# A change to a kernel

A Trainium2 kernel in Tile. Each change is traced through the code before it is run; then its result is given, and at the end why.

## The inputs

From the reference program:

~~~python
kernel_name = 'mk_adj_resnorm_d4_adj_256_2de995'
~~~

The reference program's inputs, by name, type and shape:

~~~text
x: float32 [3327, 256]
adj: int32 [3327, 3327]
L0_gnn_W_src_w: float32 [256, 256]
L0_gnn_W_src_b: float32 [256]
L0_gnn_W_tgt_w: float32 [256, 256]
L0_gnn_W_tgt_b: float32 [256]
L0_gnn_a_w: float32 [256]
L1_gnn_W: float32 [256, 256]
L1_gnn_a: float32 [512]
L2_gnn_W_fc: float32 [256, 256]
L2_gnn_b_fc: float32 [256]
L2_gnn_w_att: float32 [512]
L2_gnn_b_att: float32 []
L3_gnn_t: float32 []
L3_gnn_W1: float32 [4, 256, 64]
L3_gnn_a1: float32 [4, 128]
L3_gnn_W2: float32 [4, 256, 64]
L3_gnn_a2: float32 [4, 128]
~~~

## The kernel

This version passes the check below. Parts that the changes do not touch are left out, as marked.

~~~python
from contextlib import ExitStack
import concourse.bass as bass
import concourse.tile as tile
from concourse import mybir
from concourse.masks import make_identity
from concourse._compat import with_exitstack
F32 = mybir.dt.float32
BF16 = mybir.dt.bfloat16
I32 = mybir.dt.int32
U32 = mybir.dt.uint32
U16 = mybir.dt.uint16
AF = mybir.ActivationFunctionType
ALU = mybir.AluOpType
AX = mybir.AxisListType
PSUM = bass.MemoryType.PSUM
DRAM = bass.MemoryType.DRAM
P = 128
BANK = 512
SLOPE = 0.2
EPS = 1e-5
BIG = 1e30
KMAX = 56
FIRST = 3
BASE = 4096
SETS = (4, 7, 9, 6)
LEVELS = {
    4: (56, 37, 33, 29),
    6: (56, 39, 35, 33, 30, 27),
    7: (56, 39, 36, 34, 32, 29, 27),
    9: (56, 40, 37, 35, 33, 32, 30, 28, 26),
}
FAR = 1e6
ROW = 260
# ... lines 34 to 39 stand in the diff
    tc: tile.TileContext,
    x: bass.AP,
    x_t: bass.AP,
    adj: bass.AP,
    adj_t: bass.AP,
    w_src_t: bass.AP,
    b_src: bass.AP,
    w_tgt_t: bass.AP,
    b_tgt: bass.AP,
    a_w: bass.AP,
    l1_w_t: bass.AP,
    l1_a: bass.AP,
    l2_w: bass.AP,
    l2_b: bass.AP,
    l2_att: bass.AP,
    l2_batt: bass.AP,
    l3_w1: bass.AP,
    l3_a1: bass.AP,
    l3_w2: bass.AP,
    l3_a2: bass.AP,
    out: bass.AP,
):
    nc = tc.nc
    n, dim = x.shape
    nt = -(-n // P)
    kc = dim // P
    heads = l3_w1.shape[0]
    hd = l3_w1.shape[2]
    assert dim == kc * P and heads * hd == dim
    def rows_of(it):
        return min(P, n - it * P)
    ctx.enter_context(nc.allow_non_contiguous_dma(reason="biases as columns, weights by heads"))
    const = ctx.enter_context(tc.tile_pool(name="const", bufs=1))
    nodes = ctx.enter_context(tc.tile_pool(name="nodes", bufs=1))
    small = ctx.enter_context(tc.tile_pool(name="small", bufs=4))
    dram = ctx.enter_context(tc.tile_pool(name="dram", bufs=1, space=DRAM))
    ident = const.tile([P, P], F32, name="ident")
    make_identity(nc, ident)
    minus_half = const.tile([P, 1], F32, name="minus_half")
    nc.vector.memset(minus_half, -0.5)
    h = [nodes.tile([P, dim], F32, name=f"h{it}") for it in range(nt)]
    at_d = dram.tile([nt * P, n], BF16, name="at_d")
    assert n <= BASE
    table_d = dram.tile([n + 1, ROW], F32, name="table_d")
    EARLY = sum(SETS[:-1])
    w1 = const.tile([P, kc, dim + 2], F32, name="w1")
    feats_d = dram.tile([EARLY * P, dim + 2], F32, name="feats_d")
    rate1_d, *rate3_d = [
        [
            dram.tile([nh * (nt // 4 + (b < nt % 4)), P], F32, name=f"rate{x}{b}_d")
# ... lines 90 to 103 left out
    def load_row(work, src, name, tag=None):
        size = src.shape[0]
        if tag is None:
            t = work.tile([P, size], F32, tag="row_" + name, name=name, bufs=1)
        else:
            t = work.tile([P, size], F32, tag=tag, name=name, bufs=4)
        nc.sync.dma_start(
            t, bass.AP(tensor=src.tensor, offset=src.offset, ap=[[0, P], [1, size]])
# ... lines 112 to 117 left out
    def dots(work, dst, weight, row, nh):
        for c in range(kc):
            t = work.tile([P, dim], F32, tag="spread", name="dots", bufs=4)
            nc.vector.tensor_mul(t, weight[:, c, :dim], row)
            nc.vector.tensor_reduce(
                dst[:, c, :], t.rearrange("p (h d) -> p h d", h=nh), axis=AX.X, op=ALU.add
            )
    def attend(it, prob, proj, pool, psum, acc, col, width, copies):
        pn = rows_of(it)
        for g, j0 in enumerate(range(0, nt, 4)):
# ... lines 128 to 137 left out
            if whole < len(js):
                parts.append((rows_of(js[-1]), whole, whole + 1))
            for w, lo, hi in parts:
                if copies[g % len(copies)] == "v":
                    nc.vector.tensor_copy(pt[:w, lo:hi, :pn], ptp[:w, lo:hi, :pn])
                else:
                    nc.scalar.copy(pt[:w, lo:hi, :pn], ptp[:w, lo:hi, :pn])
# ... lines 145 to 185 left out
        for s, it in enumerate(block):
# ... lines 187 to 200 left out
        for s, it in enumerate(block):
# ... lines 202 to 209 left out
    def sparse0(lost):
        GROUP, TURNS, LEAD, SPREAD = 4, 22, 8, 8
        starts = [sum(SETS[:s]) for s in range(len(SETS))]
        with ExitStack() as s0:
            const0 = s0.enter_context(tc.tile_pool(name="s_const", bufs=1))
            io0 = s0.enter_context(tc.tile_pool(name="s_io", bufs=2))
            gath = s0.enter_context(tc.tile_pool(name="gath", bufs=1))
            ps0 = s0.enter_context(tc.tile_pool(name="s_ps", bufs=2, space=PSUM))
# ... lines 218 to 238 left out
            for c in range(kc):
                t = io0.tile([P, dim], F32, tag="minus", name="dots0")
                nc.vector.tensor_mul(t, w_tgt[:, c, :dim], a_row)
                nc.vector.tensor_reduce(w_tgt[:, c, dim : dim + 1], t, axis=AX.X, op=ALU.add)
# ... lines 243 to 249 left out
            nc.scalar.copy(a_ps[:, dim : dim + 1], ones[:, :1])
# ... lines 251 to 256 left out
            code = const0.tile([65, BANK], BF16, name="code")
            nc.vector.memset(code, 0.0)
            nc.vector.memset(code[64:65, :], 1.0)
            for row, pattern in ((0, [[16, BANK // 16], [0, 16]]), (32, [[0, BANK // 16], [1, 16]])):
                digit = io0.tile([P, PIECE], I32, tag="adj_i", name="digit", bufs=3)
                nc.gpsimd.iota(digit[:33, :BANK], pattern=pattern, base=0, channel_multiplier=0)
                nc.vector.tensor_copy(code[row : row + 1, :], digit[row : row + 1, :BANK])
            leads = const0.tile([65, len(banks_n), P], BF16, name="leads")
            nc.vector.memset(leads, 1.0)
            for b, (lo, _) in enumerate(banks_n):
                nc.vector.memset(leads[64:65, b, :], float(lo))
            upto = const0.tile([P, P], F32, name="upto")
            digit = io0.tile([P, PIECE], I32, tag="adj_i", name="digit", bufs=3)
            nc.gpsimd.iota(digit[:, :P], pattern=[[1, P]], base=0, channel_multiplier=0)
            nc.vector.tensor_copy(upto, digit[:, :P])
            own_i = const0.tile([P, nt], U32, name="own_i")
            for s, size in enumerate(SETS):
                nc.gpsimd.iota(
                    own_i[:, starts[s] : starts[s] + size], pattern=[[P, size]], base=0,
                    channel_multiplier=1,
                )
            marks = const0.tile([P, nt, 2], F32, name="own_marks")
            nc.vector.tensor_copy(marks[:, :, 0], own_i)
            minus_own = const0.tile([P, nt], F32, name="minus_own")
            nc.vector.tensor_scalar_mul(minus_own, own_i, -1.0)
            diag_i = const0.tile([P, nt], I32, name="diag_i")
            nc.vector.memset(diag_i, 0)
            for lo, hi in ((0, n // P), (n // P, nt)):
                if lo < hi:
                    nc.scalar.dma_start(
                        diag_i[: min(P, n - lo * P), lo:hi],
                        bass.AP(
                            tensor=adj.tensor, offset=adj.offset + lo * P * (n + 1),
                            ap=[[n + 1, min(P, n - lo * P)], [P * (n + 1), hi - lo]],
                        ),
                    )
            nc.vector.tensor_copy(marks[:, :, 1], diag_i)
            counts = const0.tile([P, nt, len(pieces) + 2], F32, name="counts")
            nc.vector.memset(counts, 0.0)
            nc.vector.tensor_scalar(
                counts[:, :, len(pieces)], marks[:, :, 1], -1.0, -float(KMAX),
                op0=ALU.mult, op1=ALU.add,
            )
            x_t_p = x_t.rearrange("(c p) n -> p c n", p=P)
# ... lines 301 to 307 stand in the diff
                s = max(s for s in range(len(SETS)) if starts[s] <= it)
                at0 = (it - starts[s]) * P
                return own_d[s][at0 : at0 + P, :]
            def columns_of(it):
                pn = rows_of(it)
                xt = io0.tile([P, kc, P], F32, tag="xt", name="xt", bufs=4)
                nc.sync.dma_start(xt[:, :, :pn], x_t_p[:, :, it * P : it * P + pn])
                return xt, pn
            def project(p, xt, pn, weight, bias=None):
                for k in range(kc):
                    nc.tensor.matmul(
                        p[:pn, : weight.shape[2]], xt[:, k, :pn], weight[:, k, :],
                        start=(k == 0), stop=(k == kc - 1 and bias is None),
                    )
                if bias is not None:
                    nc.tensor.matmul(
                        p[:pn, : weight.shape[2]], ones[:1, :pn], bias, start=False, stop=True
                    )
            def targets(it):
                xt, pn = columns_of(it)
                row = io0.tile([P, ROW], F32, tag="row", name="row", bufs=3)
                if pn < P:
                    nc.vector.memset(row, 0.0)
                pt = ps0.tile([P, BANK], F32, tag="acc", name="pt")
                project(pt, xt, pn, w_tgt, bt_row)
# ... lines 333 to 339 stand in the diff
                yield
                pss = ps0.tile([P, BANK], F32, tag="v", name="pss", bufs=3)
                project(pss, xt, pn, w_src, bs_row)
                yield
                minus = io0.tile([P, dim + 1], F32, tag="minus", name="minus")
                if pn < P:
                    nc.vector.memset(minus, 0.0)
                    nc.scalar.dma_start(own_rows(it)[pn:, AT_X : AT_X + dim], minus[pn:, :dim])
                nc.scalar.mul(minus[:pn], pss[:pn, : dim + 1], -1.0)
# ... lines 349 to 355 stand in the diff
                dram.tile([size * P, dim], F32, name=f"sums{s}_d") for s, size in enumerate(SETS)
            ]
            def chunks_of(w):
                if w == BANK:
                    half = BANK // 2
                    return [
                        lambda v, lo=lo: v.rearrange("p (x i) -> p x i", x=2)[
                            :, :, lo : min(half, lo + 52)
                        ]
                        for lo in range(0, half, 52)
                    ]
                count = -(-w // 104)
                ends = [w * c // count for c in range(count + 1)]
                return [lambda v, lo=lo, hi=hi: v[:, lo:hi] for lo, hi in zip(ends, ends[1:])]
            chunks = [chunks_of(hi - lo) for lo, hi in banks_n]
            len_c = sum(map(len, chunks))
            placed = {}
            listed = {}
            def steps_of(s):
                return SETS[s] * (len(banks_n) + 2) + 8
            def neighbours(s):
                size = SETS[s]
                keys = io0.tile([P, max(SETS)], F32, tag="keys", name="keys")
                ranks = io0.tile([P, max(SETS)], F32, tag="ranks", name="ranks")
                ranks_i = io0.tile([P, max(SETS)], U32, tag="ranks_i", name="ranks_i")
                key_rows = io0.tile([P, max(SETS) * P], F32, tag="key_rows", name="key_rows", bufs=1)
                payloads, loaded, cast, filled, cands, founds = [], {}, {}, {}, {}, {}
                of_rows = {}
                all_pieces = [(t, p) for t in range(size) for p in range(len(pieces))]
                units = [(t, b) for t in range(size) for b in range(len(banks_n))]
                def load(t, p):
                    lo, hi = pieces[p]
                    it, pn = starts[s] + t, rows_of(starts[s] + t)
                    adj_i = loaded[t, p] = io0.tile(
                        [P, PIECE], I32, tag="adj_i", name="adj_i", bufs=3
                    )
                    copy_rows(
                        nc.sync, adj_i[:pn, : hi - lo], adj[it * P : it * P + pn, lo:hi]
                    )
                def convert(t, p):
                    lo, hi = pieces[p]
                    it, pn = starts[s] + t, rows_of(starts[s] + t)
                    adj_b = cast[t, p] = io0.tile(
                        [P, PIECE], BF16, tag="adj_b", name="adj_b", bufs=3
                    )
                    if pn < P:
                        nc.vector.memset(adj_b, 0.0)
                    nc.scalar.activation(
                        adj_b[:pn, : hi - lo], loaded.pop((t, p))[:pn, : hi - lo], AF.Copy,
                        accum_out=counts[:pn, it, p : p + 1],
                    )
                def fill(t, b):
                    lo, hi = banks_n[b]
                    w, at0 = hi - lo, lo % PIECE
                    adj_b = cast[t, lo // PIECE]
                    v = filled[t, b] = ps0.tile([P, BANK], F32, tag="v", name="v", bufs=3)
                    nc.tensor.matmul(v[:, :w], leads[:, b, :], code[:, :w], start=True, stop=False)
                    own0 = (starts[s] + t) * P
                    own = lo <= own0 < hi
                    nc.tensor.matmul(
                        v[:, :w], raised, adj_b[:, at0 : at0 + w], start=False, stop=not own
                    )
                    if own:
                        wo = min(P, hi - own0)
                        nc.tensor.matmul(
                            v[:, own0 - lo : own0 - lo + wo], raised, minus_one[:, :wo],
                            start=False, stop=True,
                        )
                def scan(t, b):
                    if b == 0:
                        cands[t] = io0.tile([P, 8 + 8 * len_c], F32, tag="cand", name="cand")
                    spread = cands[t][:, 8:].rearrange("p (f c) -> p c f", f=8)
                    v, w = filled.pop((t, b)), banks_n[b][1] - banks_n[b][0]
                    c0 = sum(map(len, chunks[:b]))
                    for c, view in enumerate(chunks[b]):
                        nc.vector.max(spread[:, c0 + c, :], view(v[:, :w]))
                def sort(t):
                    cand = cands.pop(t)
                    few = cand[:, : 8 + FIRST * len_c]
                    nc.vector.max(cand[:, :8], cand[:, 8 + FIRST * len_c :])
                    found = founds[t] = io0.tile([P, KMAX], F32, tag="found", name="found")
                    for r in range(0, KMAX, 8):
                        nc.vector.max(found[:, r : r + 8], few)
                        if r + 8 < KMAX:
                            nc.vector.match_replace(
                                out=few, in_to_replace=found[:, r : r + 8], in_values=few,
                                imm_value=0.0,
                            )
# ... lines 444 to 450 stand in the diff
                    )
                    nc.scalar.copy(payload[:, KMAX:], marks[:, it, :])
                    payloads.append(payload)
                    junk = io0.tile([P, KMAX], F32, tag="junk_f", name="junk")
                    missing = counts[:, it, len(pieces) + 1 :]
                    nc.vector.tensor_scalar(
# ... lines 457 to 462 stand in the diff
                        keys[:, t : t + 1], counts[:, it, len(pieces) + 1 :], AF.Identity,
                        bias=minus_own[:, it : it + 1], scale=-4096.0,
                    )
                    key_diag = io0.tile([P, P], F32, tag="key_diag", name="key_diag")
                    nc.scalar.activation(key_diag, ident, AF.Copy, scale=keys[:, t : t + 1])
                    return key_diag
                def spread_key(t, key_diag):
                    row = ps0.tile([P, BANK], F32, tag="v", name="key_row", bufs=3)
                    nc.tensor.matmul(row[:, :P], ones, key_diag, start=True, stop=True)
                    return row
                def keep_key(t, row):
                    nc.scalar.copy(key_rows[:, t * P : (t + 1) * P], row[:, :P])
                turning = {}
                def turn_key(t, stage):
                    if t < 0 or t >= size:
                        return
                    if stage == 0:
                        turning[t] = key(t)
                    elif stage == 1:
                        turning[t] = spread_key(t, turning[t])
                    else:
                        keep_key(t, turning.pop(t))
                for k in all_pieces[:3]:
                    load(*k)
                convert(*all_pieces[0])
                for g in range(-2, len(units)):
                    if g + 2 < len(units):
                        t, b = units[g + 2]
                        if b % 2 == 0:
                            at = all_pieces.index((t, b // 2))
                            if at + 1 < len(all_pieces):
                                convert(*all_pieces[at + 1])
                            if at + 3 < len(all_pieces):
                                load(*all_pieces[at + 3])
                        fill(t, b)
                    if g >= 0:
                        t, b = units[g]
                        scan(t, b)
                        if b == 0:
                            of_rows[t] = sources(starts[s] + t)
                            next(of_rows[t])
                        if b in (3, 5):
                            next(of_rows[t])
# ... lines 506 to 513 left out
                for stage in range(3):
                    yield
                    turn_key(size - 1, stage)
                yield
                yield
                for t in range(size):
                    junk = io0.tile([P, max(SETS) * P], U16, tag="junk_r", name="junk2", bufs=1)
                    nc.vector.tensor_scalar(
                        junk[:, : size * P], key_rows[:, : size * P], keys[:, t : t + 1], 0.0,
                        op0=ALU.is_gt, op1=ALU.add, accum_out=ranks[:, t : t + 1],
                    )
                nc.vector.tensor_copy(ranks_i[:, :size], ranks[:, :size])
                placed[s] = ranks_i, payloads
                if s == 0:
                    permute(size, ranks, ranks_i, payloads)
                yield
            def permute(size, ranks, ranks_i, payloads):
                at = io0.tile([P, 2, max(SETS)], F32, tag="places", name="places", bufs=1)
                tile_i, tile_f, row_f = ranks_i[:, :size], at[:, 0, :size], at[:, 1, :size]
                nc.vector.tensor_scalar(
                    tile_i, tile_i, 7, None, op0=ALU.logical_shift_right
                )
                nc.vector.tensor_copy(tile_f, tile_i)
                nc.vector.scalar_tensor_tensor(
                    row_f, tile_f, -float(P), ranks[:, :size], op0=ALU.mult, op1=ALU.add
                )
                cols = size * (KMAX + 2)
                assert cols <= BANK and n >= P
                sorted_ps = ps0.tile([P, BANK], F32, tag="v", name="sorted", bufs=3)
                for t in range(size):
                    unit = io0.tile([P, P], F32, tag="key_diag", name="unit")
                    nc.vector.tensor_scalar(
                        unit, upto, row_f[:, t : t + 1], None, op0=ALU.is_equal
                    )
                    pick = io0.tile([P, max(SETS)], F32, tag="keys", name="pick")
                    nc.vector.tensor_scalar(
                        pick[:, :size], upto[:, :size], tile_f[:, t : t + 1], None, op0=ALU.is_equal
                    )
                    moving = io0.tile(
                        [P, size, KMAX + 2], F32, tag="moving", name="moving"
                    )
                    nc.vector.tensor_tensor(
                        moving, payloads[t][:, None, :].to_broadcast([P, size, KMAX + 2]),
                        pick[:, :size, None].to_broadcast([P, size, KMAX + 2]), op=ALU.mult,
                    )
                    nc.tensor.matmul(
                        sorted_ps[:, :cols], unit, moving.rearrange("p t k -> p (t k)"),
                        start=(t == 0), stop=(t == size - 1),
                    )
                lst = io0.tile([P, max(SETS), KMAX + 2], U32, tag="lst", name="lst")
                nc.vector.tensor_copy(
# ... lines 565 to 583 stand in the diff
                nc.vector.tensor_scalar(
                    pen[:, : SETS[s]], listed[s][:, : SETS[s], KMAX + 1], 0.0, -FAR,
                    op0=ALU.is_equal, op1=ALU.mult,
                )
            tiles = [(s, t) for s, size in enumerate(SETS) for t in range(size)]
            places = {key: LEVELS[SETS[key[0]]][key[1]] for key in tiles}
            def cuts_of(kt):
                ends = list(range(0, kt, GROUP)) + [kt]
                if kt % GROUP == 1:
                    ends[-2] -= 1
                return list(zip(ends, ends[1:]))
            parts = [(key, k0, k1) for key in tiles for k0, k1 in cuts_of(places[key])]
            SHIFT = (12 - len(parts)) % TURNS
            held = {}
            between = []
# ... lines 599 to 605 stand in the diff
                )
            def gather(q):
                (s, t), k0, k1 = parts[q]
                if (s, t) not in held:
                    gather_own(s, t)
                entry = held[s, t]
                g = gath.tile([P, GROUP, ROW], F32, tag=f"g{(q + SHIFT) % TURNS}", name="g")
                for k in range(k0, k1):
                    nc.gpsimd.indirect_dma_start(
                        out=g[:, k - k0, :], out_offset=None, in_=table_d[:, :],
                        in_offset=bass.IndirectOffsetOnAxis(
                            ap=entry["lst"][:, k : k + 1], axis=0
                        ),
                    )
                    if k % 2 and between:
                        between.pop(0)()
                entry["g"][k0] = g
            def lay_out(s, t):
                entry, kt = held[s, t], places[s, t]
                minus = entry["minus"] = ps0.tile([P, BANK], F32, tag="minus", name="minus_ps")
                nc.scalar.copy(minus[:, : dim + 1], entry["own"][:, : dim + 1])
                if kt < KMAX:
                    at = nt + starts[s] + t
                    nc.scalar.copy(lost[:, at : at + 1], entry["lst"][:, kt : kt + 1])
            def largest(y, rows, minus_src, m):
                nc.vector.tensor_tensor(
                    y, rows, minus_src[:, None, :].to_broadcast([P, m, dim + 1]), op=ALU.max
                )
            def weighted(y, sc):
                nc.vector.scalar_tensor_tensor(
                    y, y, 1.0, a_ps[:, : dim + 1], op0=ALU.mult, op1=ALU.mult, accum_out=sc
                )
            def score(q):
                (s, t), k0, k1 = parts[q]
                entry, kt, m = held[s, t], places[s, t], k1 - k0
                own, g, minus_src = entry["own"], entry["g"][k0], entry["minus"][:, : dim + 1]
                if k0 == 0:
                    entry["sc"] = io0.tile([P, KMAX + 1], F32, tag="sc", name="sc", bufs=3)
                    y_own = io0.tile([P, 1, dim + 1], F32, tag="y_own", name="y_own", bufs=1)
                    largest(y_own, own[:, None, AT_TGT : AT_TGT + dim + 1], minus_src, 1)
                sc = entry["sc"]
                y = io0.tile([P, GROUP, dim + 1], F32, tag="y0", name="y0")
                largest(y[:, :m, :], g[:, :m, : dim + 1], minus_src, m)
                if k0 == 0:
# ... lines 650 to 656 left out
            def weights(s, t):
                entry = held[s, t]
                kt, sc = places[s, t], entry["sc"]
                top = io0.tile([P, 1], F32, tag="top", name="top")
                nc.vector.tensor_reduce(
                    top, sc[:, : kt + 1], axis=AX.X, op=ALU.max, negate=True
                )
                total = entry["total"] = io0.tile([P, 1], F32, tag="total", name="total", bufs=3)
                w = entry["w"] = io0.tile([P, KMAX + 1], F32, tag="w0", name="w0", bufs=3)
# ... lines 666 to 668 left out
            def combine(s, t, i):
                entry = held[s, t]
                kt, w = places[s, t], entry["w"]
                k0, k1 = cuts_of(kt)[i]
                g = entry["g"][k0]
# ... lines 674 to 677 left out
                if i == 0:
                    entry["acc"] = ps0.tile([P, 2, dim], F32, tag="acc", name="acc0")
                    own_row = entry["own"][:, AT_TGT : AT_TGT + dim]
# ... lines 681 to 683 left out
                acc, m = entry["acc"], k1 - k0
# ... lines 685 to 694 left out
            def add_input(s, t):
                entry = held[s, t]
                inv = io0.tile([P, 1], F32, tag="inv0", name="inv0")
                nc.vector.reciprocal(inv, entry["total"])
                y = entry["y"] = io0.tile([P, dim], F32, tag="hs", name="hs")
                nc.vector.scalar_tensor_tensor(
                    y, entry["acc"][:, 0, :], inv, entry["own"][:, AT_X : AT_X + dim],
                    op0=ALU.mult, op1=ALU.add,
                )
                nc.vector.scalar_tensor_tensor(
                    y, entry["acc"][:, 1, :], inv, y, op0=ALU.mult, op1=ALU.add
                )
            def put_back(s, t):
                entry = held.pop((s, t))
                nc.gpsimd.indirect_dma_start(
                    out=sums_d[s][:, :],
                    out_offset=bass.IndirectOffsetOnAxis(
                        ap=entry["lst"][:, KMAX : KMAX + 1], axis=0
                    ),
                    in_=entry["y"][:, :], in_offset=None,
# ... lines 715 to 721 left out
            def finish_sums(s):
                for _ in settle(s):
                    pass
            def settle(s):
# ... lines 726 to 737 left out
                size = SETS[s]
                nc.vector.tensor_scalar(rstd[:, :size], mv[:, :size, 1], EPS, None, op0=ALU.add)
# ... lines 740 to 757 left out
            def load_next():
                nc.sync.dma_start(w1[:, :, :dim], l1_w_t.rearrange("(c p) f -> p c f", p=P))
                for v in (l1_a[dim:], l1_a[:dim]):
                    t = io0.tile([P, dim], F32, tag="minus", name="row1")
                    nc.sync.dma_start(
                        t, bass.AP(tensor=v.tensor, offset=v.offset, ap=[[0, P], [1, dim]])
                    )
                    rows1.append(t)
            def early_bank():
                return ps0.tile([P, BANK], F32, tag="v", name="early", bufs=3)
            def dots_next(x):
                for c in range(kc):
                    t = io0.tile([P, dim], F32, tag="hs", name="dots1")
                    nc.vector.tensor_mul(t, w1[:, c, :dim], rows1[x])
                    nc.vector.tensor_reduce(
                        w1[:, c, dim + x : dim + x + 1], t, axis=AX.X, op=ALU.add
                    )
            def turn_next(it):
# ... lines 776 to 781 left out
                nc.scalar.copy(ht, bank[:, : kc * P].rearrange("p (k i) -> p k i", k=kc))
            def project_next(it):
                ht, p = turned1.pop(it), early_bank()[:, : dim + 2]
                project(p, ht, P, w1)
                f = io0.tile([P, ROW], F32, tag="row", name="feat1", bufs=3)
                last = p[:, dim : dim + 1]
                nc.scalar.activation(f[:, dim : dim + 1], last, AF.Exp)
                nc.scalar.activation(f[:, dim + 1 : dim + 2], last, AF.Exp, scale=SLOPE - 1.0)
                nc.scalar.activation(
                    columns1[:, it : it + 1], p[:, dim + 1 :], AF.Exp, scale=1.0 - SLOPE
                )
                nc.scalar.activation(f[:, :dim], p[:, :dim], AF.Copy, scale=f[:, dim : dim + 1])
                at0 = it * P
                nc.sync.dma_start(feats_d[at0 : at0 + P, :], f[:, : dim + 2])
                for b, block in enumerate(blocks):
                    if it == block[-1]:
                        m, t = early_bank()[:, :P], len(block)
                        nc.tensor.matmul(
                            m[:t], columns1[:, block[0] : block[0] + t], ident, start=True,
                            stop=True,
                        )
                        row = io0.tile([P, P], F32, tag="key_diag", name="rate_rows1")
                        nc.scalar.copy(row[:t], m[:t])
                        nc.sync.dma_start(rate1_d[b][:, :], row[:t])
            none = io0.tile([1, ROW], F32, tag="row", name="none", bufs=3)
            nc.vector.memset(none, 0.0)
            nc.vector.memset(none[:, dim : dim + 1], -FAR)
            nc.scalar.dma_start(table_d[0:1, :], none)
            first = neighbours(0)
            for it in range(nt):
                for _ in targets(it):
                    pass
                next(first, None)
                next(first, None)
            for _ in first:
                pass
            ends, begins = {}, {}
            for q, (key, k0, k1) in enumerate(parts):
                if k1 == places[key]:
                    ends[q] = key
                if k0 == 0 and key[1] == 0:
                    begins[key[0]] = q
            due = {}
            def at_step(q, what, *args):
                due.setdefault(q, []).append(lambda: what(*args))
            def once_placed(q, what, *args):
                due_gathers.setdefault(q, []).append(lambda: what(*args))
            due_gathers = {}
            for q, (key, k0, _) in enumerate(parts):
# ... lines 831 to 839 stand in the diff
                for i in range(count):
                    at_step(q + 1 + i * SPREAD // max(count, SPREAD), combine, *key, i)
                at_step(q + 10, add_input, *key)
                at_step(q + 13, between.append, lambda key=key: put_back(*key))
                if key[1] == SETS[key[0]] - 1 and key[0] < len(SETS) - 1:
                    at_step(q + 21, take, key[0])
                    at_step(q + 27, finish_sums, key[0])
                    at_step(q + 33, finish_root, key[0])
                    at_step(q + 37, finish, key[0])
            at = begins[len(SETS) - 1]
            at_step(at - 12, load_next)
            at_step(at - 6, dots_next, 0)
            at_step(at - 4, dots_next, 1)
            for s in range(len(SETS) - 1):
                for it in range(starts[s], starts[s] + SETS[s]):
                    at_step(at, turn_next, it)
                    at_step(at + 2, project_next, it)
                    at += 2
                if s == len(SETS) - 3:
                    at = max(at, begins[len(SETS) - 1] + 38)
            for s in range(1, len(SETS)):
                lo, hi = starts[s] * P, min(n, (starts[s] + SETS[s]) * P)
                copy_rows(nc.sync, own_d[s][: hi - lo, AT_X : AT_X + dim], x[lo:hi, :])
# ... lines 863 to 871 stand in the diff
                owed[at] = steps
            for q in range(LEAD):
                gather(q)
            done = 0
            for q in range(len(parts)):
                left = [(d, c) for d, c in owed.items() if d >= q]
                goal = max((-(-(c - done) // (d - q + 1)) for d, c in left), default=0)
                for _ in range(goal):
                    while next(ahead[0], ahead) is ahead:
                        ahead.pop(0)
                    done += 1
                for what in due.pop(q, []):
                    what()
                if q + LEAD < len(parts):
                    for what in due_gathers.pop(q + LEAD, []):
                        what()
                    gather(q + LEAD)
                score(q)
                if q in ends:
                    weights(*ends[q])
            for q in sorted(due):
                for what in due[q]:
                    what()
                while between:
                    between.pop(0)()
            assert not between
            nc.vector.tensor_reduce(lost[:, :nt], counts, axis=AX.X, op=ALU.add)
            def last_group():
                s = len(SETS) - 1
                take(s)
                for _ in range(4):
                    yield
                yield from settle(s)
                finish_root(s)
                yield
                for lo in range(0, SETS[s], 6):
                    finish(s, lo, lo + 6)
                    yield
            return last_group()
    def dense0():
        with ExitStack() as l0:
            work = l0.enter_context(tc.tile_pool(name="work0", bufs=2))
            proj0 = l0.enter_context(tc.tile_pool(name="proj0", bufs=1))
# ... lines 915 to 917 left out
            io0 = l0.enter_context(tc.tile_pool(name="io0", bufs=2))
            relus = l0.enter_context(tc.tile_pool(name="relus", bufs=8))
            ps_sc = l0.enter_context(tc.tile_pool(name="ps_sc", bufs=2, space=PSUM))
            ps0 = l0.enter_context(tc.tile_pool(name="ps0", bufs=1, space=PSUM))
# ... lines 922 to 973 left out
            def finish0(it, z):
# ... lines 975 to 978 left out
                nc.vector.tensor_reduce(top[:pn], z[:pn], axis=AX.X, op=ALU.max, negate=True)
# ... lines 980 to 987 left out
            for it in range(nt):
# ... lines 989 to 1008 left out
                for lo, hi in zip(cuts, cuts[1:]):
# ... lines 1010 to 1030 left out
                    for q in range(G):
                        groups = [g for g in range(P // G) if g * G + q < pn]
                        for c in range(kc):
                            rs = []
                            for g in groups:
# ... lines 1036 to 1048 left out
                                rs.append(r)
# ... lines 1050 to 1064 left out
                for _ in pending:
                    pass
                pending = finish0(it, z)
            for _ in pending:
                pass
    def layers(rs, early=0, rest=None):
        work = rs.enter_context(tc.tile_pool(name="work", bufs=2))
        feats = rs.enter_context(tc.tile_pool(name="feats", bufs=1))
        rates = rs.enter_context(tc.tile_pool(name="rates", bufs=1))
        edges = rs.enter_context(tc.tile_pool(name="edges", bufs=3))
# ... lines 1075 to 1083 left out
        class Layer:
# ... lines 1085 to 1100 left out
            def project(self, j, ht, banks):
# ... lines 1102 to 1110 left out
                if self.leaky:
# ... lines 1112 to 1122 left out
                    size, at0 = len(blocks[b]), j - blocks[b][0]
# ... lines 1124 to 1129 left out
                    nc.scalar.activation(
                        self.columns[:, : nh * size].rearrange("p (h s) -> p h s", h=nh)[
# ... lines 1132 to 1135 left out
                else:
# ... lines 1137 to 1141 left out
                    for s in range(3):
                        nc.scalar.copy(f[:pn, s, : dim + 1], v[:pn])
# ... lines 1144 to 1146 left out
            def send_rates(self, b, banks):
                m, t = misc(banks), self.nh * len(blocks[b])
                nc.tensor.matmul(m[:t, :P], self.columns[:, :t], ident, start=True, stop=True)
                row = work.tile([P, P], F32, tag="spread", name="rate_rows", bufs=4)
                nc.scalar.copy(row[:t], m[:t, :P])
                nc.gpsimd.dma_start(self.rate_d[b][:, :], row[:t])
# ... lines 1153 to 1162 left out
            def weigh(self, j, b, at, h_of):
# ... lines 1164 to 1167 left out
                nc.vector.scalar_tensor_tensor(
                    e[:pn, : c1 - c0], self.rate[b][:pn, h_of, : c1 - c0], q,
                    at[:pn, : c1 - c0], op0=ALU.max, op1=ALU.mult,
                )
                return e
        def adjacent(j, b, first=False):
# ... lines 1174 to 1176 left out
            at = edges.tile([P, wide], BF16, tag="at", name="at")
            if not first:
                copy_rows(nc.sync, at[:pn, :w], at_d[j * P : j * P + pn, c0:c1])
                return at
            at_i = edges.tile([P, wide], I32, tag="e", name="at_i", bufs=8)
            copy_rows(nc.sync, at_i[:pn, :w], adj_t[j * P : j * P + pn, c0:c1])
            nc.scalar.copy(at[:pn, :w], at_i[:pn, :w])
            copy_rows(nc.scalar, at_d[j * P : j * P + pn, c0:c1], at[:pn, :w])
            return at_i
        def turn(it, banks):
# ... lines 1187 to 1193 left out
            nc.scalar.copy(
# ... lines 1195 to 1213 left out
        def work_off(steps=1):
            while steps and pending:
                if next(pending[0], pending) is pending:
                    pending.pop(0)
                else:
                    steps -= 1
        def work_until(done):
            while not done():
                assert pending
                work_off()
        def one_head(layer, nxt, banks_next):
            for b, block in enumerate(blocks):
                work_until(lambda: not layer.leaky or layer.rate[b] is not None)
                accs = [bank(s) for s in range(len(block))]
                for j in range(nt):
                    pj = rows_of(j)
                    work_until(lambda: layer.feat[j] is not None)
                    at = adjacent(j, b, layer is l1)
                    if layer.leaky:
                        e = layer.weigh(j, b, at, 0)
                    for s, it in enumerate(block):
                        pn = rows_of(it)
                        for part in range(1 if layer.leaky else 3):
                            f = layer.feat[j] if layer.leaky else layer.feat[j][:, part, :]
                            a = e if layer.leaky else at
# ... lines 1239 to 1245 left out
                    if layer is l1 and b == 0:
                        work_off(2 if j > 10 else 1)
                        fetch([j + 3])
                        if j > early and late:
                            l1.load_rates(late.pop(0))
# ... lines 1251 to 1264 left out
                pending.append(prepare(nxt, b, banks_next, normed=False))
        def many_heads(layer, nxt, finish):
            pairs = layer.nh // 2
            for b, block in enumerate(blocks):
# ... lines 1269 to 1273 left out
                for j in range(nt):
                    pj = rows_of(j)
                    work_until(lambda: layer.feat[j] is not None)
                    at = adjacent(j, b)
                    es = [layer.weigh(j, b, at, h_of) for h_of in range(layer.nh)]
# ... lines 1279 to 1301 left out
                for x, (lo, hi) in enumerate(parts):
                    for p in range(pairs):
                        nc.scalar.copy(o[:, p, lo:hi], accs[x][p][:, : hi - lo])
                for x, (lo, hi) in enumerate(parts):
                    nc.scalar.copy(sums[:, lo:hi], accs[x][pairs][:, : hi - lo])
                pending.append(finish(b, o, sums))
        def staged(units, stages):
            last = max(at for _, at in units) + max(lag for lag, _ in stages)
            for step in range(last + 1):
                for lag, what in reversed(stages):
                    for unit, at in units:
                        if at + lag == step:
# ... lines 1314 to 1334 left out
        def finish_hidden(b, o, sums):
# ... lines 1336 to 1341 left out
            def spread(u):
# ... lines 1343 to 1359 left out
                nc.scalar.copy(t[:, :, : hi - lo], m[:, :, : hi - lo])
# ... lines 1361 to 1365 left out
            def elu(u):
                lo, hi = cols(u)
                v, t = o[:, :, lo:hi], held.pop(u[0])[:, :, : hi - lo]
# ... lines 1369 to 1375 left out
            yield from staged(units, [(0, spread), (3, scale), (6, elu), (7, project)])
# ... lines 1377 to 1381 left out
        def finish_last(b, o, sums):
# ... lines 1383 to 1413 left out
            def add(s):
                it = block[s]
                pn = rows_of(it)
                v, t = held.pop(s)
# ... lines 1418 to 1424 left out
            yield from staged([(s, s) for s in range(len(block))], [(0, back), (3, add)])
# ... lines 1426 to 1439 left out
        def load_heads(w, a):
            def load(t):
# ... lines 1442 to 1447 left out
                for s, name in enumerate(("src", "dst")):
                    r = work.tile([P, dim], F32, tag="spread", name=name, bufs=4)
                    nc.sync.dma_start(
                        r.rearrange("p (h d) -> p h d", h=heads),
                        bass.AP(
# ... lines 1453 to 1456 left out
                    rows.append(r)
# ... lines 1458 to 1473 left out
        for b, block in enumerate(blocks):
            if block[-1] < early:
                late.append(b)
            else:
                assert block[0] >= early
                pending.append(prepare(l1, b, (7,)))
# ... lines 1480 to 1485 left out
        if early:
            l1.load_rates(late.pop(0))
# ... lines 1488 to 1491 left out
        def second():
            made.append(
# ... lines 1494 to 1519 left out
    with ExitStack() as fs:
        ps_f = fs.enter_context(tc.tile_pool(name="ps_f", bufs=1, space=PSUM))
        most = small.tile([P, 2], F32, tag="most", name="most")
        nc.vector.tensor_reduce(most[:, 0:1], lost, axis=AX.X, op=ALU.max)
# ... lines 1524 to 1534 left out
def build(arrays):
# ... lines 1536 to 1541 left out
    args.append(
# ... lines 1543 to 1580 left out
~~~

## The check

Each version is built for the chip and then run in the instruction-level simulator with its race detector on. The run must end, and the outputs must be finite and agree with the reference within bounds. A version can fail by a data race, a semaphore race, a deadlock, NaN or inf, wrong values, a read of memory that it has not written, or a refusal by the build. The simulator fills memory that was never written with NaN and refuses most reads of bytes that still belong to an earlier tile. Tile gives a tile its slot at its first write; tiles of one tag take their slots in the order in which the code first writes them, while other ready work may be reordered; a deadlock over slots is found when the kernel is built.

## Change 1, to the kernel above

~~~diff
--- before.py
+++ after.py
@@ -34,6 +34,7 @@
 AT_X = 257
 AT_TGT = 513
 OWN = 773
+AT_LIST = OWN
 @with_exitstack
 def gat_stack(
     ctx: ExitStack,
@@ -301,7 +302,7 @@
             own_d = []
             for s, size in enumerate(SETS):
                 lo, hi = starts[s] * P, min(n, (starts[s] + size) * P)
-                own_d.append(dram.tile([size * P, OWN], F32, name=f"own{s}_d"))
+                own_d.append(dram.tile([size * P, OWN if s == 0 else AT_LIST + KMAX + 2], F32, name=f"own{s}_d"))
                 if s == 0:
                     copy_rows(nc.gpsimd, own_d[s][: hi - lo, AT_X : AT_X + dim], x[lo:hi, :])
             def own_rows(it):
@@ -333,7 +334,7 @@
                 yield
                 nc.scalar.copy(row[:pn], pt[:pn, :ROW])
                 nc.scalar.dma_start(table_d[1 + it * P : 1 + it * P + pn, :], row[:pn])
-                nc.scalar.dma_start(own_rows(it)[:, AT_TGT:], row)
+                nc.scalar.dma_start(own_rows(it)[:, AT_TGT:OWN], row)
                 yield
             def sources(it):
                 xt, pn = columns_of(it)
@@ -349,7 +350,7 @@
                 nc.scalar.dma_start(own_rows(it)[:, : dim + 1], minus)
                 yield
             lists_d = [
-                dram.tile([size * P, KMAX + 2], U32, name=f"lists{s}_d")
+                dram.tile([size * P, AT_LIST + KMAX + 2], F32, name=f"lists{s}_d")
                 for s, size in enumerate(SETS)
             ]
             sums_d = [
@@ -444,7 +445,7 @@
                 def note(t):
                     it, found = starts[s] + t, founds.pop(t)
                     payload = io0.tile(
-                        [P, KMAX + 2], U32 if s else F32, tag=f"pay{t}", name="payload", bufs=1
+                        [P, KMAX + 2], F32, tag=f"pay{t}" if s == 0 else "pay", name="payload", bufs=1 if s == 0 else 3
                     )
                     nc.vector.tensor_scalar(
                         payload[:, :KMAX], found, 1.0 - BASE, 0.0, op0=ALU.add, op1=ALU.max
@@ -457,6 +458,8 @@
                         junk, found, BASE - 0.5, 0.0, op0=ALU.is_lt, op1=ALU.add,
                         accum_out=missing,
                     )
+                    if s:
+                        nc.scalar.dma_start(own_d[s][t * P : (t + 1) * P, AT_LIST:], payload)
                 def key(t):
                     it = starts[s] + t
                     nc.scalar.activation(
@@ -565,19 +568,30 @@
                     lst[:, :size, :].rearrange("p t k -> p (t k)"), sorted_ps[:, :cols]
                 )
                 listed[0] = lst
+            staged = {}
             def write_list(s, t):
-                ranks_i, payloads = placed[s]
-                nc.gpsimd.indirect_dma_start(
-                    out=lists_d[s][:, :],
-                    out_offset=bass.IndirectOffsetOnAxis(ap=ranks_i[:, t : t + 1], axis=0),
-                    in_=payloads[t][:, :], in_offset=None,
-                )
+                if t < SETS[s]:
+                    stage = staged[s, t] = io0.tile([P, AT_LIST + KMAX + 2], F32, tag="stage", name="stage")
+                    nc.sync.dma_start(stage, own_d[s][t * P : (t + 1) * P, :])
+                if t:
+                    ranks_i, _ = placed[s]
+                    nc.gpsimd.indirect_dma_start(
+                        out=lists_d[s][:, :],
+                        out_offset=bass.IndirectOffsetOnAxis(ap=ranks_i[:, t - 1 : t], axis=0),
+                        in_=staged.pop((s, t - 1))[:, :], in_offset=None,
+                    )
             def read_lists(s):
+                read = io0.tile([P, AT_LIST + KMAX + 2], F32, tag="stage", name="read")
+                read = read[:, : max(SETS) * (KMAX + 2)].rearrange("p (t k) -> p t k", k=KMAX + 2)
+                nc.sync.dma_start(
+                    read[:, : SETS[s], :],
+                    lists_d[s].rearrange("(t p) k -> p t k", p=P)[:, :, AT_LIST:],
+                )
                 lst = io0.tile([P, max(SETS), KMAX + 2], U32, tag="lst", name="lst")
-                nc.gpsimd.dma_start(
-                    lst[:, : SETS[s], :], lists_d[s].rearrange("(t p) k -> p t k", p=P)
-                )
                 listed[s] = lst
+                return read
+            def keep_lists(s, read):
+                nc.scalar.copy(listed[s][:, : SETS[s], :], read[:, : SETS[s], :])
             pens = {}
             def judge(s):
                 pen = pens[s] = io0.tile([P, max(SETS)], F32, tag="pen", name="pen")
@@ -599,7 +613,10 @@
             def gather_own(s, t):
                 entry = held[s, t] = {"g": {}}
                 lst = entry["lst"] = listed[s][:, t, :]
-                own = entry["own"] = io0.tile([P, OWN], F32, tag="own", name="own_of", bufs=4)
+                own = entry["own"] = io0.tile([P, OWN], F32, tag="own", name="own_of", bufs=3)
+                if s:
+                    nc.sync.dma_start(own, lists_d[s][t * P : (t + 1) * P, :OWN])
+                    return
                 nc.gpsimd.indirect_dma_start(
                     out=own[:, :], out_offset=None, in_=own_d[s][:, :],
                     in_offset=bass.IndirectOffsetOnAxis(ap=lst[:, KMAX : KMAX + 1], axis=0),
@@ -831,9 +848,11 @@
                 if k0 == 0:
                     if key[1] == 0:
                         at_step(q, judge, key[0])
-                        at_step(q, lay_out, *key)
+                        if key[0]:
+                            once_placed(q - 2, gather_own, *key)
+                        at_step(q - 2 if key[0] else q, lay_out, *key)
                     else:
-                        once_placed(q - 3, gather_own, *key)
+                        once_placed(q - 2, gather_own, *key)
                         at_step(q - 2, lay_out, *key)
             for q, key in ends.items():
                 count = len(cuts_of(places[key]))
@@ -863,9 +882,12 @@
             ahead, owed, steps = [], {}, 0
             for s in range(1, len(SETS)):
                 at = begins[s] - LEAD - 2
-                at_step(at, read_lists, s)
+                reads = {}
+                at_step(at - 1, lambda s, reads: reads.update({s: read_lists(s)}), s, reads)
+                at_step(at, lambda s, reads: keep_lists(s, reads[s]), s, reads)
+                at -= 1
                 at -= SETS[s] // 2 + 1
-                for it in range(SETS[s]):
+                for it in range(SETS[s] + 1):
                     at_step(at, between.append, lambda s=s, it=it: write_list(s, it))
                 ahead.append(neighbours(s))
                 steps += steps_of(s)
~~~

### Trace

1. The hunks, in order.
 - `AT_LIST = OWN` = 773.
 - `own_d[s]` for s ≥ 1 widens from 773 to 773 + 58 = 831 columns; set 0 stays at 773.
 - The `targets` DMA now stops at `OWN`.
 - `lists_d` goes from [size·128, 58] U32 to [size·128, 831] F32.
 - `payload` is F32 always; for s ≥ 1 it uses one tag `pay` with 3 slots.
 - `note` sends the payload to `own_d[s]` columns 773:831.
 - `write_list` is pipelined: call t loads tile t into tag `stage` (the default 2 slots of `io0`) and scatters tile t−1.
 - `read_lists` reads into a `stage` tile; `keep_lists` copies to U32 `lst`.
 - `gather_own` for s ≥ 1 becomes a plain sync load of `lists_d`; tag `own` drops from 4 slots to 3.
 - The timing of `gather_own` and `lay_out` moves to q − 2.
 - The read moves to `at - 1`, the keep to `at`, the list writes start one step earlier, and there are SETS[s] + 1 of them.

2. Row layout. Columns 0:257 come from `minus`, 257:513 from x, 513:773 from `row` (260 wide), 773:831 from `payload`. Padding rows of the last tile are zeroed: `row` and `minus` get memsets when pn < P, and `own_rows(it)[pn:, AT_X : AT_X + dim]` is written from zeros. The destination `[:, AT_TGT:OWN]` is 260 wide, equal to `row`. For set 0, 773 columns match `[P, OWN]`. The whole 831-wide row has writers, so `stage` loads only written bytes, provided that `neighbours(s)` has run first. `owed[at] = steps` sets that deadline at the step in which the writes are queued, and the `goal` loop runs before `due.pop(q, [])`. This closes.

3. Payload slots. For s ≥ 1 `payloads` still holds the tiles, but `write_list` takes `ranks_i, _`, so the last reader is the DMA in `note`. Three rotating slots suffice. For s = 0 the tags `pay0` to `pay3` keep one slot each for `permute`. The values are integers of at most a few thousand, exact in F32, and `keep_lists` casts them on ScalarE rather than in a DMA; the Trainium skill's DMA page allows a casting DMA only from GpSimd, and none is used here.

4. Shapes. `read[:, : max(SETS) * (KMAX + 2)]` is 9·58 = 522 of 831 columns, viewed as [P, 9, 58]. The source is [P, size, 58] with partitions in dim 0 on the SBUF side. Legal. Space: `stage` adds 2·3324 = 6648 bytes, `own` gives back 3092, the payload tags give back some; the total cannot be formed from the printed lines.

5. Stage slots. For s = 1: call 0 writes stage 0; call 1 writes stage 1, scatters 0; call 2 takes slot 0 after scatter 0; and so on. The scatter of t−1 is always issued before the load of t+1. `read` takes the slot after stage 6, which is that of stage 5, already scattered in call 6. No cycle in slots.

6. Are all scatters issued before `read_lists`? The writes sit in `between`, drained only by `if k % 2 and between: between.pop(0)()` in `gather`, so the count has to be made by hand. Parts per tile are ceil(kt/4). Set 0 (56, 37, 33, 29): 14 + 10 + 9 + 8 = 41. Set 1: 14 + 10 + 9 + 9 + 8 + 8 + 7 = 65. Set 2: 14 + 10 + 10 + 9 + 9 + 8 + 8 + 7 + 7 = 82. So begins = 0, 41, 106, 188.

7. Set 1 in the new code. at = 41 − 8 − 2 = 31; the read is due at 30, the keep at 31; then at = 30, minus 7 // 2 + 1 = 4, gives 26. Eight calls are queued at q = 26. Pops come from gather(34) to gather(37) in steps 26 to 29. Those parts belong to tile 3 of set 0 (parts 33 to 40), with k0 = 4, 8, 12, 16, four rows each, two odd k each: eight pops. That would fit exactly, if nothing else is in the queue.

8. Is anything else in the queue? `at_step(q + 13, between.append, lambda key=key: put_back(*key))` runs for each end. Tile (0, 0) ends at part 13, so its `put_back` is appended at step 26 as well. The `ends` loop registers before the `for s in range(1, len(SETS))` loop, so `put_back` stands first. The queue at step 26 is put_back, W0 to W7: nine entries. Step 26 pops put_back and W0; 27 pops W1, W2; 28 pops W3, W4; 29 pops W5, W6. At step 30 `for what in due.pop(q, [])` runs `read_lists(1)` before `gather(38)` pops W7.

9. W7 is `write_list(1, 7)`, the call that only scatters stage 6, the last 128 of set 1's 896 rows. So the DMA in `read_lists(1)` stands in program order ahead of that scatter. Tile's dependencies follow the traced order: the scatter waits for the read, never the reverse. The 128 ranks of those rows have no writer in `lists_d[1]` at the read, and `lists_d[1]` is a fresh DRAM tile, written nowhere else in the printed lines. The read takes never-written bytes on every schedule.

10. The old timing, as a test of the count: seven calls queued at 31 − 4 = 27, read at 31, gathers 35 to 38 give eight pops; `put_back` of step 26 was already popped at 26. All seven fit. The fault thus comes from the extra call together with the one-step shift.

11. Set 2: at = 106 − 10 − 1 − 5 = 90; ten calls; gathers 98 to 102; read at 95. Part 98 is the last group (27, 29) of tile 5 of set 1, kt = 29, with one odd k. Pops: 1 + 2·4 = 9. Again the last scatter follows the read. Set 3: seven calls at 173, gathers 181 to 184 give eight pops, and no `put_back` falls in steps 173 to 176 (170 and 178 are the nearest). It fits.

12. Remaining places. `gather_own` for the first tile of a set runs when q + 8 = begins − 2, that is q = 31 for set 1, after `keep_lists` in `due[31]` and after W7 popped in step 30; its load of `lists_d[:, :OWN]` is late enough. What would follow the bad read, if the run went on past it: the unwritten entries in `read` would go through `nc.scalar.copy` to U32 `lst` and become row indices for `table_d` gathers, which need not be valid neighbours.

13. Forecast. The build shows no slot cycle and no illegal operand in the printed lines. Tile orders the accesses as traced, so no race is expected. The certain fault is `read_lists(1)`, and later `read_lists(2)`, reading the rows of the last list tile before their scatter: a read of never-written DRAM. The label could shift to NaN if only the values are reported; the cause is the unwritten read.

Verdict before the run: it reads memory that it has not written, or goes out of bounds (chance of passing: 4 in 100).

### Result

The version produced NaN or inf.

~~~text
NonfiniteError: lists1_d_206 has 7424 nan elements, 14.285714285714285%
~~~

## Trying a fix

Steps 8 and 9 already found this. The 7424 NaN elements are 128 rows of 58 columns, as many as one of the seven calls scatters into `lists1_d`: 1/7 is 14.285714%. They are W7's rows. Step 11's set 2 has the same shortfall, so the shared start must move, not only set 1's.

~~~diff
--- before.py
+++ after.py
@@ -887,5 +887,5 @@
                 at_step(at, lambda s, reads: keep_lists(s, reads[s]), s, reads)
                 at -= 1
-                at -= SETS[s] // 2 + 1
+                at -= SETS[s] // 2 + 2
                 for it in range(SETS[s] + 1):
                     at_step(at, between.append, lambda s=s, it=it: write_list(s, it))
~~~

Set 1 queues eight calls at 25, ahead of `put_back` at 26; parts 33 to 36 pop them by step 28. Set 2 queues ten at 89; parts 97 to 102 pop 1 + 1 + 8 = 10 by step 94, before the read at 95: no spare. Set 3 queues seven at 172 with ten pops. `neighbours` must finish one step earlier, which `owed` follows. Slot counts are unchanged and the build passed; a later fault could still be hidden. Chance of passing: 86 in 100.

The patched version passed the check.

Under the check, the pass agrees with the count for sets 1 and 2; the version was not run on a chip. The patch cures the order: the last scatter is now issued before its read. It gives up one step of the time that `neighbours` has before its deadline in `owed`. Set 2's ten pops for ten calls leave no spare, and nothing printed tests before `read_lists` that `between` is empty.

## Why change 1 failed

The rule, from the code: all of a set's scatters must have left `between` when its read is issued, because Tile keeps the order in which the accesses are traced. Before change 1 only the spacing of steps protected this: seven calls at step 27 had eight pops before the read at step 31.

A chip would be harmed too: the program reads rows not yet scattered and uses them as gather indices.

The trace in hindsight. The forecast was right. Steps 7 to 9 decided it, and recounted, the parts (41, 65, 82) and begins (0, 41, 106, 188) hold. Steps 7 to 9 hold. Step 6 is wrong on one point: it says that `between` is drained only in `gather`, but the loop over `sorted(due)` after the main loop drains it too, too late to matter here.

The results settle set 1, and that left-out lines did not spoil the count of `between`. Step 13 allowed for the NaN report. Step 11's second fault in set 2 (nine pops for ten calls) was not reached in the first run; the patched version moves both sets and passes. Step 4 left the space total open; the patched version keeps the `stage` tiles, so space was not the obstacle.

To carry over. When writes are queued and drained a few per step, and a change adds a call or moves the read earlier, count the queue's entries, other users included, against the pops before the read is issued. Tile orders accesses as traced, so a write popped after the read does not reach it.
